# Windowed-attention transformer, retention, feed-forward and mixture-of-experts blocks over two sequences

A Trainium2 kernel in raw Bass, and a series of changes to it. Each change is traced through the code, then its result is given.

The kernel runs two sequences in a hardware loop over `b`, and inside it two attention layers in a loop over `l`; later phases apply normalisation, a retention block, a feed-forward block and eight experts. The tensor engine computes row scores ahead of time by `LEAD` steps so that the vector engine can reduce their maxima, then computes the score units again with bias and maximum rows held in `stack`. Scores, units and transposes share the eight PSUM banks `ps[0]` to `ps[7]`, which are handed over by counting semaphores such as `nat_mm`, `max_done`, `sg_mm` and `at_copied`. The sync engine loads weights and copies rows into `stack`. `Stages.meet` joins four engines inside a layer, and `end_round` joins all five engines while the gpsimd engine clears the work semaphores.

## The inputs

The reference program's inputs, by name, type and shape:

~~~text
x: int32 [2, 1024]
mask_BS_i1_0: int32 [2, 1024]
itok_BS_0_999: int32 [2, 1024]
itok_BS_0_63: int32 [2, 1024]
mask_BS_i0_1: int32 [2, 1024]
mask_BS_b0_1: bool [2, 1024]
L0_tok_emb: float32 [128, 192]
L0_tok_Wq: float32 [2, 192, 192]
L0_tok_bq: float32 [2, 192]
L0_tok_Wk: float32 [2, 192, 192]
L0_tok_bk: float32 [2, 192]
L0_tok_Wv: float32 [2, 192, 192]
L0_tok_bv: float32 [2, 192]
L0_tok_Wo: float32 [2, 192, 192]
L0_tok_bo: float32 [2, 192]
L0_tok_W1: float32 [2, 768, 192]
L0_tok_b1: float32 [2, 768]
L0_tok_W2: float32 [2, 192, 768]
L0_tok_b2: float32 [2, 192]
L0_tok_g1: float32 [2, 192]
L0_tok_beta1: float32 [2, 192]
L0_tok_g2: float32 [2, 192]
L0_tok_beta2: float32 [2, 192]
L0_tok_gf: float32 [192]
L0_tok_betaf: float32 [192]
L0_tok_Wc: float32 [128, 192]
L0_tok_bc: float32 [128]
L0_attn_decay_logit: float32 [128]
L0_attn_W_out: float32 [128, 128]
L0_attn_b_out: float32 [128]
L0_attn_conv_w: float32 [128, 1, 5]
L0_attn_conv_b: float32 [128]
L0_attn_ln1_g: float32 [128]
L0_attn_ln1_b: float32 [128]
L0_attn_ln2_g: float32 [128]
L0_attn_ln2_b: float32 [128]
L0_attn_W1: float32 [256, 128]
L0_attn_b1: float32 [256]
L0_attn_W2: float32 [128, 256]
L0_attn_b2: float32 [128]
L0_ffn_Wg: float32 [128, 8]
L0_ffn_bg: float32 [8]
L0_ffn_W1: float32 [8, 128, 512]
L0_ffn_b1: float32 [8, 512]
L0_ffn_W2: float32 [8, 512, 128]
L0_ffn_b2: float32 [8, 128]
~~~

## The kernel

This version passes the check below. Parts that the changes do not touch are left out, as marked.

~~~python
from contextlib import ExitStack
import numpy as np
import concourse.bass as bass
from concourse import mybir
ALU = mybir.AluOpType
ACT = mybir.ActivationFunctionType
AX = mybir.AxisListType
F32 = mybir.dt.float32
BF16 = mybir.dt.bfloat16
F16 = mybir.dt.float16
F32R = mybir.dt.float32r
I32 = mybir.dt.int32
U8 = mybir.dt.uint8
P = 128
B, T = 2, 1024
NB = T // P
CH = 512
NC = T // CH
BPC = CH // P
L, D, H, FF = 2, 192, 12, 768
DH = D // H
DLO, DHI = P, D - P
DM = 128
HID = 256
KC = 5
E, EH = 8, 512
EPS = 1e-5
BAND_OUT = -1e9
KB_HI, KB_LO = -9984.0, -16.0
Q_ROWS = ((0, 16, 32), (48, 64), (80,))
K_ROWS = ((0, 48, 80), (16, 64), (32,))
NPIECE = 96
R_BIAS = 96
R_FULL = 98
R_MAX = 100
K_NAT = 100
K_ALL = 103
VW = 3 * DH + 1
HH = H // 2
LEAD = 24
PV_LAG = 4
PARTS = ((0, 0), (0, 1), (1, 0))
SHARE = 6
RING = 6
U = NB * H
ROW = U - LEAD
def window(n):
    return [m for m in (n - 1, n, n + 1) if 0 <= m < NB]
def program(nc, x, pad, emb, wqkv, wo, w1, w2, rw, lnl, lnf, wc, ident, band, cols, decay, convw, wout, bo2,
            ln12, aw1, ab1, aw2, ab2, wg, bg, mw1, mb1, mw2, mb2, qrows, krows, out):
    with ExitStack() as ctx:
        def sb(name, shape, dt):
            return ctx.enter_context(nc.sbuf_tensor(name, shape, dt))
        work_sems = []
        def sem(name, work=True):
            s = ctx.enter_context(nc.semaphore(name))
            if work:
                work_sems.append(s)
            return s
        ps = [ctx.enter_context(nc.psum_tensor(f"bank{i}", [P, CH], F32)) for i in range(8)]
# ... lines 61 to 136 left out
        with ExitStack() as layers:
            def lsb(name, shape, dt):
                return layers.enter_context(nc.sbuf_tensor(name, shape, dt))
# ... lines 140 to 152 left out
        with ExitStack() as retention:
            def rsb(name, width):
                return retention.enter_context(nc.sbuf_tensor(name, [P, width], F32))[:, :]
# ... lines 156 to 171 left out
        spare = sem("spare", False)
        const_in = sem("const_in", False)
        setup = sem("setup", False)
        stage = sem("stage")
        ids_in = sem("ids_in")
        pad_in = sem("pad_in")
        kb_out = sem("kb_out")
        rows_in = sem("rows_in")
        onehot_ready = sem("onehot_ready")
        padf_ready = sem("padf_ready")
        emb_mm = sem("emb_mm")
        emb_cp = sem("emb_cp")
        dve_own = sem("dve_own")
        act_own = sem("act_own")
        pool_own = sem("pool_own")
        wqkv_in = sem("wqkv_in")
# ... lines 188 to 268 left out
        ROUNDS = 1 + L + 1
        class Link:
            def __init__(self, eng, own):
                self.eng, self.own, self.count = eng, own, 0
            def link(self, ins):
                self.count += 1
                ins.then_inc(self.own, 1)
                self.eng.wait_ge(self.own, self.count)
            def mark(self, ins):
                self.count += 1
                ins.then_inc(self.own, 1)
                return self.count
            def restart(self):
                self.count = 0
        class Stages:
            def __init__(self, eng):
                self.eng, self.count = eng, 0
            def meet(self):
                self.arrive()
                self.pass_()
            def arrive(self):
                self.count += 1
                self.eng.drain().then_inc(stage, 1)
            def pass_(self):
                self.eng.wait_ge(stage, 4 * self.count)
            def restart(self):
                self.count = 0
        def end_round(eng, r, clears=False):
            eng.drain().then_inc(arrive, 1)
            eng.wait_ge(arrive, 5 * r + 5)
            eng.sem_inc(spare, 1)
            if clears:
                eng.sem_clear(range(first, last + 1))
            eng.drain().then_inc(go, 1)
            eng.wait_ge(go, 5 * r + 5)
            eng.sem_inc(spare, 1)
        def blk(n, k=1):
            return slice(n * P, (n + k) * P)
        def nat_bank(v):
            return ps[v % 4] if v < LEAD else ps[v % 2]
        def half(b):
            return slice(b * HH, (b + 1) * HH)
        block = ctx.enter_context(nc.Block())
        @block.sync
        def _(sp):
            def load_qkv(l):
                w = wqkv[bass.ds(l, 1), :, :].rearrange("o k n -> (o k) n")
                sp.dma_start(wqa[:, :], w[0:DLO, :]).then_inc(wqkv_in, 16)
                sp.dma_start(wqb[0:DHI + 1, :], w[DLO:D + 1, :]).then_inc(wqkv_in, 16)
            def load_rest(l):
                o = wo[bass.ds(l, 1), :, :].rearrange("o k n -> (o k) n")
                a = w1[bass.ds(l, 1), :, :].rearrange("o k n -> (o k) n")
                b = w2[bass.ds(l, 1), :, :].rearrange("o k n -> (o k) n")
                r = rw[bass.ds(l, 1), :, :].rearrange("o k n -> (o k) n")
                g = lnl[bass.ds(l, 1), :, :].rearrange("o k n -> (o k) n")
                for dst, src in ((woa[:, :], o[0:DLO, :]), (wob[0:DHI + 1, :], o[DLO:D + 1, :]),
                                 (w1a[:, :], a[0:DLO, :]), (w1b[0:DHI + 1, :], a[DLO:D + 1, :]),
                                 (w2s[:, :, :], b.rearrange("(j p) n -> p j n", p=P)),
                                 (rwb[0:DHI + 1, :], r[DLO:D + 1, :]),
                                 (lna[:, :], g[0:DLO, :]), (lnb[0:DHI, :], g[DLO:D, :])):
                    sp.dma_start(dst, src).then_inc(wrest_in, 16)
            consts = [
                (idf[:, :], ident), (bandf[:, :, :], band), (colc[:, :], cols), (embs[:, :], emb),
                (lfa[:, :], lnf[0:DLO, :]), (lfb[0:DHI, :], lnf[DLO:D, :]),
                (wca[:, :], wc[0:DLO, :]), (wcb[0:DHI + 1, :], wc[DLO:D + 1, :]),
                (dcol[:, 0:1], decay), (cw[:, :], convw), (wos[:, :], wout), (bo2s[:, :], bo2),
                (l12[:, :], ln12), (aw1s[:, :], aw1), (ab1s[:, :], ab1), (aw2s[:, :, :], aw2), (ab2s[:, :], ab2),
                (wgs[:, :], wg), (bgs[:, :], bg), (mb1s[:, :, :], mb1), (mb2s[:, :], mb2),
            ]
            for dst, src in consts:
                sp.dma_start(dst, src).then_inc(const_in, 16)
            sp.wait_ge(const_in, 16 * len(consts))
            sp.sem_inc(setup, 1)
            sp.wait_ge(setup, 5)
            with sp.Fori(0, B) as b:
                sp.dma_start(idsi, x[bass.ds(b, 1), :].to_broadcast([P, T])).then_inc(ids_in, 16)
                sp.dma_start(padu[:, :], pad[bass.ds(b, 1), :]).then_inc(pad_in, 16)
                load_qkv(0)
                sp.dma_start(stack[R_BIAS:R_MAX, 0:H, :].rearrange("p h t -> p (h t)"), qrows).then_inc(rows_in, 16)
                sp.dma_start(stack[R_MAX:K_ALL, H:2 * H, :].rearrange("p h t -> p (h t)"), krows).then_inc(rows_in, 16)
                sp.wait_ge(padf_ready, 1)
                for h in range(H):
                    sp.dma_start(stack[R_BIAS:R_MAX, H + h, :], kbrow[0:1, :, :]).then_inc(kb_out, 16)
                sp.wait_ge(kb_out, 16 * H)
                sp.wait_ge(rows_in, 32)
                sp.wait_ge(ids_in, 16)
                sp.wait_ge(wqkv_in, 32)
                end_round(sp, b * ROUNDS)
                with sp.Fori(0, L) as l:
                    load_rest(l)
                    for n in range(NB):
                        sp.wait_ge(mt_copied, n + 1)
                        for i in range(3):
                            sp.dma_start(stack[R_MAX + i:R_MAX + i + 1, 0:H, blk(n)],
                                         mtr[i * H:(i + 1) * H, n % 2, :]).then_inc(m_in[n % 2], 16)
                    sp.wait_ge(m_in[0], 48 * NB // 2)
# ... lines 365 to 376 left out
                sp.wait_ge(mw_in, 32)
                end_round(sp, b * ROUNDS + 1 + L)
        @block.gpsimd
        def _(pool):
            ch = Link(pool, pool_own)
            sg = Stages(pool)
            pool.wait_ge(const_in, 16 * 21)
            for t, value in ((xb[DHI:DHI + 1, :], 1.0), (atb[DHI:DHI + 1, :], 1.0), (ones[:, :], 1.0), (onesb[:, :], 1.0),
                             (q0s[:, :, :], 0.0), (epst[:, :], EPS), (xn[:, :], 0.0), (bm[:, :], 1.0),
                             (vst[:, :, :, 3 * DH:VW], 1.0)):
                ch.link(nc.gpsimd.memset(t, value))
            ch.link(nc.gpsimd.affine_select(out=bm[:, :], in_=bm[:, :], compare_op=ALU.is_ge, fill=0.0, base=0,
                                            pattern=[[1, D]], channel_multiplier=-DH))
            ch.link(nc.gpsimd.affine_select(out=bm[:, :], in_=bm[:, :], compare_op=ALU.is_ge, fill=0.0, base=DH - 1,
                                            pattern=[[-1, D]], channel_multiplier=DH))
            pool.sem_clear(pool_own)
            pool.drain().then_inc(setup, 1)
            pool.wait_ge(setup, 5)
            def rstd_of(j):
                pool.wait_ge(y_stats, j + 1)
                ch.link(nc.gpsimd.tensor_tensor(ve[:, j % 4:j % 4 + 1], mv[:, j % 4, 1:2], epst[:, :], ALU.add))
                nc.gpsimd.tensor_tensor(rstd[:, j % 4:j % 4 + 1], ve[:, j % 4:j % 4 + 1], colc[:, 3:4],
                                        ALU.pow).then_inc(y_rstd, 1)
            def split_weights(e):
                nc.gpsimd.tensor_copy(w1r[:, e % 2, 0, :], mw1s[:, e, :])
                ch.link(nc.gpsimd.tensor_copy(w2r[:, e % 2, 0, :, :], mw2s[:, e, :, :]))
                nc.gpsimd.tensor_tensor(w1r[:, e % 2, 1, :], mw1s[:, e, :], w1r[:, e % 2, 0, :].bitcast(F32),
                                        ALU.subtract)
                nc.gpsimd.tensor_tensor(w2r[:, e % 2, 1, :, :], mw2s[:, e, :, :], w2r[:, e % 2, 0, :, :].bitcast(F32),
                                        ALU.subtract).then_inc(w_split, 1)
            with pool.Fori(0, B) as b:
                end_round(pool, b * ROUNDS, True)
                with pool.Fori(0, L) as l:
# ... lines 410 to 412 left out
                    for s in range(U + 18):
                        u = s - 1
                        if 0 <= u < U and u % SHARE != SHARE - 1:
                            pool.wait_ge(p1_ready, u + 1)
                            if u >= RING:
                                pool.wait_ge(pv_mm, u - RING + 1)
                            w = len(window(u // H)) * P
                            nc.gpsimd.tensor_tensor(p2[:, u % RING, 0:w], p32[:, u % RING, 0:w], p1[:, u % RING, 0:w],
                                                    ALU.subtract).then_inc(p2_pool, 1)
                        n, r = divmod(s, H)
                        for g, at in ((0, 4), (1, 10)):
                            if r == at and n < NB:
                                k = 2 * n + g
                                if g == 0:
                                    pool.wait_ge(eg_ready, n + 1)
                                if k == 0:
                                    pool.wait_ge(v0_ready, 1)
                                if k >= 2:
                                    pool.wait_ge(comb, k - 1)
                                nc.gpsimd.tensor_tensor(
                                    pvt[:, g, 0, :, :], v0b[:, half(g), :],
# ... lines 434 to 447 left out
                sg.arrive()
                pool.wait_ge(mw_in, 32)
                split_weights(0)
                sg.pass_()
# ... lines 452 to 459 left out
                for e in range(2, E):
                    pool.wait_ge(ey_mm, NC * (e - 1))
                    split_weights(e)
                sg.meet()
                end_round(pool, b * ROUNDS + 1 + L, True)
        @block.scalar
        def _(act):
            sg = Stages(act)
            act.wait_ge(const_in, 16 * 21)
            nc.scalar.activation(idb[:, :], idf[:, :], ACT.Copy)
            nc.scalar.activation(bandb[:, :, :], bandf[:, :, :], ACT.Copy)
            nc.scalar.activation(rowe[:, :, :], idf[0:E, 0:E].unsqueeze(2).to_broadcast([E, E, P]), ACT.Copy)
            act.drain().then_inc(setup, 1)
            act.wait_ge(setup, 5)
            def norm_out(j, k, dst, gb):
                act.wait_ge(z_mm, j + 1)
                bank = ps[4 + j % 2]
                for i, (d, (g, o)) in enumerate(zip(dst, gb)):
                    ins = nc.scalar.activation(d, bank[0:d.shape[0], i * P:(i + 1) * P], ACT.Identity, bias=o, scale=g)
                ins.then_inc(ln_out, 1)
            def norm_out_d(n):
                act.wait_ge(z_mm, NB + n + 1)
                nc.scalar.activation(xn[:, 2 + n * P:2 + (n + 1) * P], ps[4 + n % 2][:, 0:P], ACT.Identity,
                                     bias=l12[:, 1:2], scale=l12[:, 0:1]).then_inc(ln_out, 1)
            with act.Fori(0, B) as b:
                for c in range(NC):
# ... lines 486 to 489 left out
                with act.Fori(0, L) as l:
# ... lines 491 to 514 left out
                    for s in range(-LEAD, U + 18):
# ... lines 516 to 525 left out
                        if s == U + 7:
                            act.wait_ge(oc_mm, 1)
                            nc.scalar.activation(ata[:, 0:1], ps[2][:, 0:1], ACT.Copy)
                            nc.scalar.activation(atb[0:DHI, 0:1], ps[2][0:DHI, 8:9], ACT.Copy).then_inc(oc_copied, 1)
                        for n in range(NB):
                            if s == H * n - 5:
# ... lines 532 to 545 left out
                        for n in range(NB):
                            if s == H * (n + 1) + 9 + 1:
# ... lines 548 to 550 left out
                                nc.scalar.activation(atb[0:DHI, n * P + t0:(n + 1) * P],
                                                     ps[5][0:DHI, 2 * P + t0:3 * P], ACT.Copy).then_inc(at_copied, 1)
                    sg.meet()
                    act.wait_ge(wrest_in, 128)
# ... lines 555 to 569 left out
                for j in range(NB):
                    norm_out(j, 0, (xa[:, blk(j)], xb[0:DHI, blk(j)]),
                             ((lfa[:, 0:1], lfa[:, 1:2]), (lfb[0:DHI, 0:1], lfb[0:DHI, 1:2])))
                nc.scalar.activation(dcol[:, 1:2], dcol[:, 0:1], ACT.Exp, scale=-1.0).then_inc(act_own, 1)
                sg.meet()
                for n in range(NB):
# ... lines 576 to 582 left out
                for n in range(NB):
                    act.wait_ge(z_mm, 2 * NB + n + 1)
                    nc.scalar.activation(ht[:, blk(n)], ps[4 + n % 2][:, 0:P], ACT.Identity, bias=l12[:, 3:4],
                                         scale=l12[:, 2:3]).then_inc(ln_out, 1)
                sg.meet()
                for i in range(NC * 2):
                    c, m = divmod(i, 2)
                    act.wait_ge(g_mm, i + 1)
                    nc.scalar.activation(gl[:, m * T + c * CH:m * T + (c + 1) * CH], ps[6 + i % 2][:, :], ACT.Gelu,
                                         bias=ab1s[:, m:m + 1]).then_inc(g_ready, 1)
                for n in range(NB):
                    act.wait_ge(z_mm, 3 * NB + n + 1)
# ... lines 595 to 597 left out
                for k in range(E * NC):
# ... lines 599 to 606 left out
                    for m in range(EH // P):
                        i = k * (EH // P) + m
                        act.wait_ge(e_mm, i + 1)
                        if i >= 4:
                            act.wait_ge(e_split, i - 3)
                        bias = mb1s[:, k // NC, m:m + 1]
                        nc.scalar.activation(eh32[:, i % 4, :], ps[4 + i % 4][:, :], ACT.Relu, bias=bias)
                        nc.scalar.activation(ehr[:, k % 2, 0, m, :], ps[4 + i % 4][:, :], ACT.Relu,
                                             bias=bias).then_inc(e_relu, 1)
                sg.meet()
                end_round(act, b * ROUNDS + 1 + L)
        @block.vector
        def _(dve):
            ch = Link(dve, dve_own)
            sg = Stages(dve)
            dve.wait_ge(const_in, 16 * 21)
            for k in range(KC):
                nc.vector.tensor_scalar(diag[:, k, :], idf[:, :], cw[:, k:k + 1], None, ALU.mult)
            dve.drain().then_inc(setup, 1)
            dve.wait_ge(setup, 5)
            def stats(j, src, wait=True):
                if wait:
                    dve.wait_ge(y_mm, j + 1)
                ch.link(nc.vector.bn_stats(stt_[:, j % 4, :], src))
                nc.vector.bn_aggr(mv[:, j % 4, :], stt_[:, j % 4, :]).then_inc(y_stats, 1)
            def normed(j, src, dst):
                dve.wait_ge(y_rstd, j + 1)
                return nc.vector.tensor_scalar(dst, src, mv[:, j % 4, 0:1], rstd[:, j % 4:j % 4 + 1],
                                               ALU.subtract, ALU.mult)
            def chunk(t, j):
                return t[:, (j % NC) * CH:(j % NC + 1) * CH]
            def heads(t):
                return t.rearrange("p (h d) -> p h d", d=DH)
            with dve.Fori(0, B) as b:
                ch.restart()
                dve.wait_ge(ids_in, 16)
                nc.vector.tensor_scalar(oneh, idsi, colc[:, 0:1], None, ALU.is_equal).then_inc(onehot_ready, 1)
                dve.wait_ge(pad_in, 16)
                ch.link(nc.vector.tensor_copy(padw[0], padu[:, :].bitcast(U8)))
                ch.link(nc.vector.tensor_copy(padw[1], padw[0]))
                ch.link(nc.vector.memset(padw[0][:, 0:1], 1.0))
                for i in range(4):
                    ins = nc.vector.tensor_scalar(kbrow[:, i, :], padw[i // 2], (KB_HI, KB_LO)[i % 2], None, ALU.mult)
                ch.link(ins)
                dve.drain().then_inc(padf_ready, 1)
                end_round(dve, b * ROUNDS)
                with dve.Fori(0, L) as l:
                    ch.restart()
                    sg.restart()
                    nc.vector.tensor_scalar(wqa[:, 0:D], wqa[:, 0:D], 0.25, None, ALU.mult)
                    nc.vector.tensor_scalar(wqb[0:DHI + 1, 0:D], wqb[0:DHI + 1, 0:D], 0.25, None,
                                            ALU.mult).then_inc(glob_ready, 1)
                    for n in range(NB):
# ... lines 660 to 676 left out
                        dve.wait_ge(v_p2, n + 1)
                        nc.vector.tensor_tensor(vst[:, n, :, 2 * DH:3 * DH], rv, vst[:, n, :, DH:2 * DH], ALU.subtract)
                    for k in range(1, 2 * H, 2):
                        dve.wait_ge(tr_mm, k + 1)
                        nc.vector.tensor_copy(stack[0:NPIECE, k, :], psb[4 + k % 4][0:NPIECE, :]).then_inc(ev_dve, 1)
                    sg.meet()
                    nc.vector.tensor_scalar(k0s[0:K_NAT, :], stack[0:K_NAT, H:2 * H, 0], colc[0:K_NAT, 1:2], None, ALU.mult)
                    nc.vector.tensor_scalar(q0s[0:K_NAT, :, :].rearrange("p a b -> p (a b)")[:, 0:H * H:H + 1],
                                            stack[0:K_NAT, 0:H, 0], colc[0:K_NAT, 1:2], colc[0:K_NAT, 2:3],
                                            ALU.mult, ALU.add).then_inc(glob_ready, 1)
                    for s in range(-LEAD, U + 18):
                        v, u = s + LEAD, s - 1
                        if s == -LEAD + 2:
                            dve.wait_ge(v0_mm, 1)
                            for g in range(2):
# ... lines 692 to 716 left out
                                v_ = ps[1 - g][0:H, 0:HH * VW].rearrange("p (h w) -> p h w", w=VW)
                                for i in range(3):
                                    ins = nc.vector.tensor_tensor(
                                        heads(og[:, i, :])[:, half(g), :], v_[:, :, i * DH:(i + 1) * DH],
                                        heads(bm[0:H, :])[:, half(g), :], ALU.mult)
                            ins.then_inc(og_ready, 1)
                        n, r = divmod(s + 10, H)
                        maximum = 0 <= n < NB and r <= 2
                        if maximum and r == 0:
                            dve.wait_ge(max_done, H * n + H)
                            dve.wait_ge(sg_mm, n + 1)
                            m_link = ch.mark(nc.vector.scalar_tensor_tensor(nm[:, :], ps[5][:, 0:H], -1.0, nmx[:, n % 3, :],
                                                                            ALU.mult, ALU.min))
                        if maximum and r == 1:
                            dve.wait_ge(dve_own, m_link)
                            m_link = ch.mark(nc.vector.tensor_tensor(nmr[:, :], nm[:, :], mcat[:, 0, :], ALU.subtract))
                        if maximum and r == 2:
                            dve.wait_ge(dve_own, m_link)
                            nc.vector.tensor_tensor(mcat[:, 2, :], nmr[:, :], mcat[:, 1, :], ALU.subtract)
                        cn, cr = divmod(s - 10, H)
                        g, cr = divmod(cr, 6)
                        combine = 0 <= cn < NB and cr <= 2
                        pv = ps[6 + g][:, 0:HH * VW].rearrange("p (h w) -> p h w", w=VW)
                        t = pvt[:, g, :, :, :]
                        if combine and cr == 0:
# ... lines 742 to 744 left out
                            c_link = ch.mark(nc.vector.tensor_tensor(t[:, 1, :, :], pv[:, :, 2 * DH:3 * DH], t[:, 0, :, :],
                                                                     ALU.add))
                        if combine and cr == 1:
                            dve.wait_ge(dve_own, c_link)
                            nc.vector.reciprocal(den[:, g, 1, :], den[:, g, 0, :])
                            c_link = ch.mark(nc.vector.tensor_tensor(t[:, 2, :, :], pv[:, :, DH:2 * DH], t[:, 1, :, :],
                                                                     ALU.add))
                        if combine and cr == 2:
                            dve.wait_ge(dve_own, c_link)
                            c_link = ch.mark(nc.vector.tensor_tensor(t[:, 3, :, :], pv[:, :, 0:DH], t[:, 2, :, :], ALU.add))
                        if v < U:
                            vn, h = divmod(v, H)
                            w = len(window(vn)) * P
                            dve.wait_ge(nat_mm, v + 1)
                            nc.vector.tensor_reduce(nmx[:, vn % 3, h:h + 1], nat_bank(v)[:, 0:w], AX.X, ALU.max,
                                                    negate=True).then_inc(max_done, 1)
                        if 0 <= u < U and u % SHARE == SHARE - 1:
                            dve.wait_ge(p1_ready, u + 1)
                            if u >= RING:
                                dve.wait_ge(pv_mm, u - RING + 1)
                            w = len(window(u // H)) * P
                            nc.vector.tensor_tensor(p2[:, u % RING, 0:w], p32[:, u % RING, 0:w], p1[:, u % RING, 0:w],
                                                    ALU.subtract).then_inc(p2_dve, 1)
                        if maximum and r == 0:
                            if n >= 1:
                                dve.wait_ge(mt_mm, n)
# ... lines 771 to 864 left out
                for k in range(E * NC + 2):
# ... lines 866 to 881 left out
                    if 1 <= k <= E * NC:
# ... lines 883 to 891 left out
                        nc.vector.scalar_tensor_tensor(ey[:, j % 2, :] if j >= NC else chunk(acc, j), ps[j % 2][:, :],
                                                       mb2s[:, j // NC:j // NC + 1], mask[:, j % 2, :],
                                                       ALU.add, ALU.mult).then_inc(ey_masked, 1)
                for n in range(NB):
# ... lines 896 to 898 left out
                sg.meet()
                end_round(dve, b * ROUNDS + 1 + L)
        @block.tensor
        def _(pe):
            sg = Stages(pe)
            mm = nc.tensor.matmul
            pe.wait_ge(const_in, 16 * 21)
            pe.drain().then_inc(setup, 1)
            pe.wait_ge(setup, 5)
            def ln_transpose(j, zc, width):
                pe.wait_ge(z_ready, zc + 1)
                if zc >= 2:
                    pe.wait_ge(ln_out, zc - 1)
                bank = ps[4 + zc % 2]
                ins = nc.tensor.transpose(bank[:, 0:P], zt[:, zc % 2, 0:P], idf[:, :])
                if width > P:
                    ins = nc.tensor.transpose(bank[0:width - P, P:2 * P], zt[:, zc % 2, P:width], idf[:, :])
                ins.then_inc(z_mm, 1)
            with pe.Fori(0, B) as b:
# ... lines 918 to 923 left out
                with pe.Fori(0, L) as l:
# ... lines 925 to 941 left out
                            ins = nc.tensor.transpose(psb[4 + k % 4][0:NPIECE, blk(n)], nat[:, n, k, :], idb[:, :])
                        ins.then_inc(tr_mm, 1)
                    sg.meet()
                    for g in range(2):
                        ins = mm(ps[6 + g][:, 0:HH * VW], onesb[0:1, :], vst[0:1, 0, half(g), :], start=True, stop=True)
                    ins.then_inc(v0_mm, 1)
                    pe.wait_ge(glob_ready, 2)
                    for s in range(-LEAD, U + 18):
                        if ROW <= s < ROW + H:
                            h = s - ROW
                            if h == 0:
                                pe.wait_ge(max_done, U)
                            for c in range(NC):
                                ins = mm(ps[c][0:H, :], q0s[0:K_NAT, h, :], stack[0:K_NAT, H + h, c * CH:(c + 1) * CH],
                                         start=h == 0, stop=h == H - 1)
                            if h == H - 1:
                                ins.then_inc(f_mm, 1)
                        if s == ROW + 18:
                            pe.wait_ge(f_norm, 1)
                            for n in range(NB):
# ... lines 962 to 974 left out
                        if s == U + 6:
                            pe.wait_ge(og_ready, 1)
                            pe.wait_ge(p1_ready, U)
                            for i in range(3):
                                mm(ps[2][:, 0:1], og[:, i, 0:DLO], ones[0:H, 0:1], start=i == 0, stop=i == 2)
                            for i in range(3):
                                ins = mm(ps[2][0:DHI, 8:9], og[:, i, DLO:D], ones[0:H, 0:1], start=i == 0, stop=i == 2)
                            ins.then_inc(oc_mm, 1)
                        v = s + LEAD
                        if v < U:
                            n, h = divmod(v, H)
                            win = window(n)
                            if v >= LEAD:
                                pe.wait_ge(max_done, v - 1)
                            elif v >= 4:
                                pe.wait_ge(max_done, v - 3)
                            s_ps = nat_bank(v)
                            q = stack[0:K_NAT, h, blk(n)]
                            edges = [(i, m) for i, m in enumerate(win) if m != n]
                            mm(s_ps[:, 0:len(win) * P], q, stack[0:K_NAT, H + h, blk(win[0], len(win))], start=True,
                               stop=False)
                            for i, m in edges:
                                ins = mm(s_ps[:, blk(i)], idb[:, :], bandb[:, 0 if m < n else 1, :], start=False,
                                         stop=(i, m) == edges[-1])
                            ins.then_inc(nat_mm, 1)
                        for n in range(NB):
                            if s == H * n - 11:
                                if n >= 3:
                                    pe.wait_ge(at_copied, n - 2)
                                elif n >= 1:
                                    pe.wait_ge(mt_copied, n)
                                for g in range(H):
                                    ins = mm(ps[5][:, g:g + 1], stack[0:K_NAT, g, blk(n)], k0s[0:K_NAT, g:g + 1],
                                             start=True, stop=True)
                                ins.then_inc(sg_mm, 1)
                            if s == H * n - 6:
                                pe.wait_ge(dg_ready, n + 1)
                                nc.tensor.transpose(psb[5][0:3 * H, 64:64 + P],
                                                    mcat[:, :, :].rearrange("p i h -> p (i h)"), idb[:, :]).then_inc(mt_mm, 1)
                            if s == H * (n + 1) + 9:
                                if n + 2 < NB:
                                    pe.wait_ge(mt_copied, n + 3)
                                elif n >= 1:
                                    pe.wait_ge(at_copied, n)
                                pe.wait_ge(comb, 2 * n + 2)
                                nc.tensor.transpose(ps[5][:, P:2 * P], att[:, n % 2, 0:DLO], idf[:, :])
                                nc.tensor.transpose(ps[5][0:DHI, 2 * P:3 * P], att[:, n % 2, DLO:D],
                                                    idf[:, :]).then_inc(at_mm, 1)
                        if 0 <= s < U:
                            n, h = divmod(s, H)
                            if h == 0:
                                pe.wait_ge(m_in[n % 2], 48 * (n // 2 + 1))
                            if s == 0:
                                pe.wait_ge(max_done, LEAD)
                            if s >= 3:
                                pe.wait_ge(p1_ready, s - 2)
                            win = window(n)
                            for i, m in enumerate(win):
                                ins = mm(ps[2 + s % 3][:, blk(i)], stack[0:K_ALL, H + h, blk(m)],
                                         stack[0:K_ALL, h, blk(n)], start=True, stop=m == n)
                                if m != n:
                                    ins = mm(ps[2 + s % 3][:, blk(i)], idb[:, :], bandb[:, 1 if m < n else 0, :],
# ... lines 1037 to 1093 left out
                for n in range(NB + 2):
                    if n < NB:
                        if n >= 4:
                            pe.wait_ge(z_ready, n - 3)
                        mm(ps[n % 4][:, 0:P], xa[:, blk(n)], idf[:, :], start=True, stop=True)
                        mm(ps[n % 4][:, P:D], xb[0:DHI, blk(n)], idf[0:DHI, 0:DHI], start=True, stop=True).then_inc(y_mm, 1)
                    if n >= 2:
                        ln_transpose(n - 2, n - 2, D)
# ... lines 1102 to 1113 left out
                for n in range(NB + 2):
                    if n < NB:
# ... lines 1116 to 1120 left out
                        mm(y, st[:, blk(n)], wos[:, :], start=False, stop=False)
                        mm(y, ones[0:2, :], bo2s[:, :], start=False, stop=True).then_inc(y_mm, 1)
                    if n >= 2:
                        ln_transpose(0, 2 * NB + n - 2, DM)
# ... lines 1125 to 1132 left out
                for n in range(NB + 2):
                    if n < NB:
# ... lines 1135 to 1137 left out
                        for m in range(2):
                            mm(y, gl[:, m * T + n * P:m * T + (n + 1) * P], aw2s[:, m, :], start=m == 0, stop=False)
                        mm(y, ones[0:1, :], ab2s[:, :], start=False, stop=True).then_inc(y_mm, 1)
                    if n >= 2:
                        ln_transpose(0, 3 * NB + n - 2, DM)
# ... lines 1143 to 1194 left out
    def y(i):
        seq.append(("y", i))
        if i >= 1:
            seq.append(("z", i - 1))
# ... lines 1199 to 1216 left out
SEQ_C = _seq_c()
def _units():
    order = [u for k in range(NB + 1) for u in ([("h", k)] if k < NB else []) + ([("x", k - 1)] if k else [])]
    return ([NB + order.index((kind, n)) for n in range(NB)] for kind in "hx")
UNIT_H, UNIT_X = _units()
_OUTS = [((2, 1024, 128), 'float32')]
def kernel(**inputs):
# ... lines 1224 to 1231 left out
    def cat(ws, bs):
        w = _np.concatenate([_np.transpose(g[t + n], (0, 2, 1)) for n in ws], axis=2)
        r = _np.concatenate([g[t + n][:, None, :] for n in bs], axis=2)
        return _np.concatenate([w, r], axis=1)
    def row(v):
        return v.reshape(1, -1)
    def columns(*vs):
        return _np.stack(vs, axis=-1)
# ... lines 1240 to 1270 left out
    for name, v in arrays.items():
        v = _np.ascontiguousarray(v)
        held[f"in_{name}"] = v
        args.append(nc.dram_tensor(f"in_{name}", v.shape, _mybir.dt.from_np(v.dtype), kind="ExternalInput").ap())
    for i, (shape, dtype) in enumerate(_OUTS):
        args.append(nc.dram_tensor(f"out_{i}", shape, _mybir.dt.from_np(_np.dtype(dtype)), kind="ExternalOutput").ap())
# ... lines 1277 to 1280 left out
~~~

## The check

Each version is built for the chip and then run in the instruction-level simulator with its race detector on. The run must end, and the outputs must be finite and agree with the reference within bounds. A version can fail by a data race (a PSUM bank conflict among them), a semaphore race, a deadlock, NaN or inf, wrong values, a read of memory that it has not written, or a refusal by the build. The simulator fills memory that was never written with NaN and refuses most reads of bytes that still belong to an earlier tile.

## Change 1, to the kernel above

~~~diff
--- before.py
+++ after.py
@@ -178,7 +178,6 @@
         kb_out = sem("kb_out")
         rows_in = sem("rows_in")
         onehot_ready = sem("onehot_ready")
-        padf_ready = sem("padf_ready")
         emb_mm = sem("emb_mm")
         emb_cp = sem("emb_cp")
         dve_own = sem("dve_own")
@@ -308,6 +307,15 @@
             return ps[v % 4] if v < LEAD else ps[v % 2]
         def half(b):
             return slice(b * HH, (b + 1) * HH)
+        consts = [
+            (idf[:, :], ident), (bandf[:, :, :], band), (colc[:, :], cols), (embs[:, :], emb),
+            (lfa[:, :], lnf[0:DLO, :]), (lfb[0:DHI, :], lnf[DLO:D, :]),
+            (wca[:, :], wc[0:DLO, :]), (wcb[0:DHI + 1, :], wc[DLO:D + 1, :]),
+            (dcol[:, 0:1], decay), (cw[:, :], convw), (wos[:, :], wout), (bo2s[:, :], bo2),
+            (l12[:, :], ln12), (aw1s[:, :], aw1), (ab1s[:, :], ab1), (aw2s[:, :, :], aw2), (ab2s[:, :], ab2),
+            (wgs[:, :], wg), (bgs[:, :], bg), (mb1s[:, :, :], mb1), (mb2s[:, :], mb2),
+        ]
+        early = 10
         block = ctx.enter_context(nc.Block())
         @block.sync
         def _(sp):
@@ -327,15 +335,7 @@
                                  (rwb[0:DHI + 1, :], r[DLO:D + 1, :]),
                                  (lna[:, :], g[0:DLO, :]), (lnb[0:DHI, :], g[DLO:D, :])):
                     sp.dma_start(dst, src).then_inc(wrest_in, 16)
-            consts = [
-                (idf[:, :], ident), (bandf[:, :, :], band), (colc[:, :], cols), (embs[:, :], emb),
-                (lfa[:, :], lnf[0:DLO, :]), (lfb[0:DHI, :], lnf[DLO:D, :]),
-                (wca[:, :], wc[0:DLO, :]), (wcb[0:DHI + 1, :], wc[DLO:D + 1, :]),
-                (dcol[:, 0:1], decay), (cw[:, :], convw), (wos[:, :], wout), (bo2s[:, :], bo2),
-                (l12[:, :], ln12), (aw1s[:, :], aw1), (ab1s[:, :], ab1), (aw2s[:, :, :], aw2), (ab2s[:, :], ab2),
-                (wgs[:, :], wg), (bgs[:, :], bg), (mb1s[:, :, :], mb1), (mb2s[:, :], mb2),
-            ]
-            for dst, src in consts:
+            for dst, src in consts[:early]:
                 sp.dma_start(dst, src).then_inc(const_in, 16)
             sp.wait_ge(const_in, 16 * len(consts))
             sp.sem_inc(setup, 1)
@@ -344,17 +344,14 @@
                 sp.dma_start(idsi, x[bass.ds(b, 1), :].to_broadcast([P, T])).then_inc(ids_in, 16)
                 sp.dma_start(padu[:, :], pad[bass.ds(b, 1), :]).then_inc(pad_in, 16)
                 load_qkv(0)
-                sp.dma_start(stack[R_BIAS:R_MAX, 0:H, :].rearrange("p h t -> p (h t)"), qrows).then_inc(rows_in, 16)
-                sp.dma_start(stack[R_MAX:K_ALL, H:2 * H, :].rearrange("p h t -> p (h t)"), krows).then_inc(rows_in, 16)
-                sp.wait_ge(padf_ready, 1)
-                for h in range(H):
-                    sp.dma_start(stack[R_BIAS:R_MAX, H + h, :], kbrow[0:1, :, :]).then_inc(kb_out, 16)
-                sp.wait_ge(kb_out, 16 * H)
-                sp.wait_ge(rows_in, 32)
                 sp.wait_ge(ids_in, 16)
                 sp.wait_ge(wqkv_in, 32)
                 end_round(sp, b * ROUNDS)
                 with sp.Fori(0, L) as l:
+                    sp.dma_start(stack[R_BIAS:R_MAX, 0:H, :].rearrange("p h t -> p (h t)"), qrows).then_inc(rows_in, 16)
+                    sp.dma_start(stack[R_MAX:K_ALL, H:2 * H, :].rearrange("p h t -> p (h t)"), krows).then_inc(rows_in, 16)
+                    for h in range(H):
+                        sp.dma_start(stack[R_BIAS:R_MAX, H + h, :], kbrow[0:1, :, :]).then_inc(kb_out, 16)
                     load_rest(l)
                     for n in range(NB):
                         sp.wait_ge(mt_copied, n + 1)
@@ -380,7 +377,7 @@
         def _(pool):
             ch = Link(pool, pool_own)
             sg = Stages(pool)
-            pool.wait_ge(const_in, 16 * 21)
+            pool.wait_ge(const_in, 16 * len(consts))
             for t, value in ((xb[DHI:DHI + 1, :], 1.0), (atb[DHI:DHI + 1, :], 1.0), (ones[:, :], 1.0), (onesb[:, :], 1.0),
                              (q0s[:, :, :], 0.0), (epst[:, :], EPS), (xn[:, :], 0.0), (bm[:, :], 1.0),
                              (vst[:, :, :, 3 * DH:VW], 1.0)):
@@ -465,7 +462,9 @@
         @block.scalar
         def _(act):
             sg = Stages(act)
-            act.wait_ge(const_in, 16 * 21)
+            for dst, src in consts[early:]:
+                act.dma_start(dst, src).then_inc(const_in, 16)
+            act.wait_ge(const_in, 16 * len(consts))
             nc.scalar.activation(idb[:, :], idf[:, :], ACT.Copy)
             nc.scalar.activation(bandb[:, :, :], bandf[:, :, :], ACT.Copy)
             nc.scalar.activation(rowe[:, :, :], idf[0:E, 0:E].unsqueeze(2).to_broadcast([E, E, P]), ACT.Copy)
@@ -619,7 +618,7 @@
         def _(dve):
             ch = Link(dve, dve_own)
             sg = Stages(dve)
-            dve.wait_ge(const_in, 16 * 21)
+            dve.wait_ge(const_in, 16 * len(consts))
             for k in range(KC):
                 nc.vector.tensor_scalar(diag[:, k, :], idf[:, :], cw[:, k:k + 1], None, ALU.mult)
             dve.drain().then_inc(setup, 1)
@@ -648,7 +647,6 @@
                 for i in range(4):
                     ins = nc.vector.tensor_scalar(kbrow[:, i, :], padw[i // 2], (KB_HI, KB_LO)[i % 2], None, ALU.mult)
                 ch.link(ins)
-                dve.drain().then_inc(padf_ready, 1)
                 end_round(dve, b * ROUNDS)
                 with dve.Fori(0, L) as l:
                     ch.restart()
@@ -680,6 +678,8 @@
                         dve.wait_ge(tr_mm, k + 1)
                         nc.vector.tensor_copy(stack[0:NPIECE, k, :], psb[4 + k % 4][0:NPIECE, :]).then_inc(ev_dve, 1)
                     sg.meet()
+                    dve.wait_ge(kb_out, 16 * H)
+                    dve.wait_ge(rows_in, 32)
                     nc.vector.tensor_scalar(k0s[0:K_NAT, :], stack[0:K_NAT, H:2 * H, 0], colc[0:K_NAT, 1:2], None, ALU.mult)
                     nc.vector.tensor_scalar(q0s[0:K_NAT, :, :].rearrange("p a b -> p (a b)")[:, 0:H * H:H + 1],
                                             stack[0:K_NAT, 0:H, 0], colc[0:K_NAT, 1:2], colc[0:K_NAT, 2:3],
~~~

The change splits the constant loads between the sync and scalar queues, and moves the copies into the bias rows of `stack` into the layer loop, with `padf_ready` removed and new vector-engine waits. Two things are to be checked: whether `kbrow` is complete before the copies start and unchanged through both layers, and whether `glob_ready` orders the tensor engine's reads of `stack` after `kb_out` and `rows_in`.

The four `tensor_scalar` instructions that fill `kbrow` stand before `end_round(dve, b * ROUNDS)` and outside `with dve.Fori(0, L) as l:`, so they run once per `b`. `end_round` begins with `eng.drain().then_inc(arrive, 1)`; the Trainium skill, page "PSUM — Partial Sum Buffer", states that a drain waits for the engine to go fully idle. The sync engine issues the copies after all five arrivals, so `kbrow` is complete. The next fill follows `dve.wait_ge(kb_out, 16 * H)` of both layers on the same engine, so no copy meets a changing row.

Each layer issues 12 copies on `kb_out`, 192 counts, and two on `rows_in`, 32 counts. The vector engine awaits both before `k0s` and `q0s`. `glob_ready` takes its first count from the `wqb` scaling and its second from `q0s`, so `pe.wait_ge(glob_ready, 2)` lies behind both waits.

For the constants, ten loads from the sync queue and eleven from the scalar queue, each issued before its own queue's wait, give the awaited 336.

Verdict: it passes the check.

Result: the version passed the check.

## Change 2, to the kernel above

~~~diff
--- before.py
+++ after.py
@@ -997,8 +997,7 @@
                                 ins = mm(s_ps[:, blk(i)], idb[:, :], bandb[:, 0 if m < n else 1, :], start=False,
                                          stop=(i, m) == edges[-1])
                             ins.then_inc(nat_mm, 1)
-                        for n in range(NB):
-                            if s == H * n - 11:
+                            if h == H - 1:
                                 if n >= 3:
                                     pe.wait_ge(at_copied, n - 2)
                                 elif n >= 1:
@@ -1007,7 +1006,8 @@
                                     ins = mm(ps[5][:, g:g + 1], stack[0:K_NAT, g, blk(n)], k0s[0:K_NAT, g:g + 1],
                                              start=True, stop=True)
                                 ins.then_inc(sg_mm, 1)
-                            if s == H * n - 6:
+                        for n in range(NB):
+                            if s == H * n - 5:
                                 pe.wait_ge(dg_ready, n + 1)
                                 nc.tensor.transpose(psb[5][0:3 * H, 64:64 + P],
                                                     mcat[:, :, :].rearrange("p i h -> p (i h)"), idb[:, :]).then_inc(mt_mm, 1)
@@ -1024,8 +1024,6 @@
                             n, h = divmod(s, H)
                             if h == 0:
                                 pe.wait_ge(m_in[n % 2], 48 * (n // 2 + 1))
-                            if s == 0:
-                                pe.wait_ge(max_done, LEAD)
                             if s >= 3:
                                 pe.wait_ge(p1_ready, s - 2)
                             win = window(n)
~~~

The change issues the `sg_mm` matmuls right after a block's last score, moves the `mcat` transpose one step later, and drops the `max_done` wait at `s == 0`. Two things are to be checked: whether the last scores in `ps[2]` and `ps[3]` are reduced before the units overwrite them, and whether the `at_copied` and `mt_copied` waits protect `ps[5]` at the new step and can always be met.

Below `LEAD` = 24, score `v` lies in `ps[v % 4]`, so scores 22 and 23 are the last in `ps[2]` and `ps[3]`. Unit 0 writes `ps[2]` and unit 1 writes `ps[3]`. Step 0 first issues score 24 behind `pe.wait_ge(max_done, v - 1)`, a wait for 23. `tensor_reduce` adds one count per score in order, so 23 counts cover score 22; step 1 waits for 24, which covers score 23. Both banks are reduced before a unit overwrites them.

Score 12n + 11 falls on step 12n - 13, where `sg_mm` now writes `ps[5]`. The `att` transposes of block n - 3 were issued at step 12n - 15, and `at_copied` at n - 2 covers their copies. They had themselves waited for `mt_copied` at n, which covers the `mcat` transpose of block n - 1 at 12n - 17. That transpose, behind `dg_ready`, reads `mcat`, which the vector engine builds from `ps[5][:, 0:H]`, so this read of block n - 1 is done too. For n of 1 and 2, `mt_copied` is awaited directly, and the first `att` transpose comes at step 21. Every awaited copy thus follows transposes already issued. The `mcat` transpose at 12n - 5 still precedes the `att` transposes at 12n - 3.

Verdict: it passes the check.

Result: the version passed the check.

## Change 3, on top of change 2

~~~diff
--- before.py
+++ after.py
@@ -37,13 +37,13 @@
 K_ALL = 103
 VW = 3 * DH + 1
 HH = H // 2
-LEAD = 24
+LEAD = 20
 PV_LAG = 4
 PARTS = ((0, 0), (0, 1), (1, 0))
 SHARE = 6
+ROW = 78
 RING = 6
 U = NB * H
-ROW = U - LEAD
 def window(n):
     return [m for m in (n - 1, n, n + 1) if 0 <= m < NB]
 def program(nc, x, pad, emb, wqkv, wo, w1, w2, rw, lnl, lnf, wc, ident, band, cols, decay, convw, wout, bo2,
@@ -720,8 +720,8 @@
                                         heads(og[:, i, :])[:, half(g), :], v_[:, :, i * DH:(i + 1) * DH],
                                         heads(bm[0:H, :])[:, half(g), :], ALU.mult)
                             ins.then_inc(og_ready, 1)
-                        n, r = divmod(s + 10, H)
-                        maximum = 0 <= n < NB and r <= 2
+                        n, r = divmod(s + 8, H)
+                        maximum = n < NB and r <= 2
                         if maximum and r == 0:
                             dve.wait_ge(max_done, H * n + H)
                             dve.wait_ge(sg_mm, n + 1)
@@ -756,7 +756,7 @@
                             vn, h = divmod(v, H)
                             w = len(window(vn)) * P
                             dve.wait_ge(nat_mm, v + 1)
-                            nc.vector.tensor_reduce(nmx[:, vn % 3, h:h + 1], nat_bank(v)[:, 0:w], AX.X, ALU.max,
+                            nc.vector.tensor_reduce(nmx[:, vn % 3, h:h + 1], ps[v % 2][:, 0:w], AX.X, ALU.max,
                                                     negate=True).then_inc(max_done, 1)
                         if 0 <= u < U and u % SHARE == SHARE - 1:
                             dve.wait_ge(p1_ready, u + 1)
~~~

The change shortens `LEAD` to 20, fixes `ROW` at 78, moves the `maximum` steps on the vector engine, rewrites their range test, and has `tensor_reduce` read `ps[v % 2]`. Two things are to be checked: whether every step on which `maximum` is true finds its `nmx` and `ps[5]` inputs written, and whether `tensor_reduce` reads the bank where the tensor engine put score `v`.

The vector loop starts at `s` = -`LEAD` = -20. There `divmod(s + 8, H)` is `divmod(-12, 12)`, which gives n = -1 and r = 0. The new test, `maximum = n < NB and r <= 2`, has no lower bound, so `maximum` is true. The two waits become `max_done` at `H * n + H` = 0 and `sg_mm` at `n + 1` = 0, and both pass at once.

The next line reads `ps[5][:, 0:H]` over all 128 partitions. The transposes printed ahead of the loop, into `psb[4 + k % 4][0:NPIECE, blk(n)]`, reach 96 of them; the columns are filled whole by the `sg_mm` matmuls, which the tensor engine issues after the last score of a block. For block 0 that is `v` = 11, step -9, eleven steps later. The read orders itself after no `sg_mm` matmul and takes memory not yet written in `ps[5]`.

The second place is faulty too. The tensor engine still puts score `v` in `nat_bank(v)`, which is `ps[v % 4]` below 20, while `tensor_reduce` reads `ps[v % 2]`. They first differ at `v` = 2, step -18. The read of `ps[5]` at step -20 stands ahead even of score 0's reduction, so it is met first.

Verdict: it reads memory that it has not written, or goes out of bounds.

Result: the version read memory that it had not written, or went out of bounds.

~~~text
RuntimeError: Attempt to read data for psum tensor bank5 (id: 6) accessed memory that's partially uninitialized
~~~
